# Macaron block: FP4 feed-forward, causal attention, FP4 feed-forward, with layer norms

A Trainium2 kernel in Tile, and a series of changes to it. Each change is traced through the code, then its result is given.

The kernel walks 32 pairs of 128-row tiles through layer norm, an FP4 feed-forward, causal attention and a second FP4 feed-forward, with each pair's residual held in one `xt` tile. Weights are quantised or split once on chip into `wguT`, `wdT`, `a16` and `wv16`; operands travel as high and low 16-bit halves, so that a few matmuls add up to nearly single-precision accuracy. The main loop is a software pipeline: `f1_step` runs the first feed-forward several pairs ahead, while `scores`, `exps` and `pv` handle pair n (`pv` also the second half of pair n-1), and `gu2`, `hh2` and `down2` finish older pairs. The tensor engine does the matmuls, the scalar engine activations and copies, the vector engine scaling and maxima, GPSIMD part of the layer norm, and the sync queue carries loads, stores and DMA transposes. Dependencies recorded in code order, pool slots, and explicit edges between Silu and Exp instructions order the work.

## The reference

~~~python
import numpy as np
import jax
import jax.numpy as jnp
def _softmax(x, axis=-1):
    return jax.nn.softmax(x, axis=axis)
def _gelu(x):
    return jax.nn.gelu(x, approximate=True)
def _silu(x):
    return jax.nn.silu(x)
def _sigmoid(x):
    return jax.nn.sigmoid(x)
def _layernorm(x, axis=-1, eps=1e-05):
    m = jnp.mean(x, axis=axis, keepdims=True)
    v = jnp.var(x, axis=axis, keepdims=True)
    return (x - m) / jnp.sqrt(v + eps)
def _scatter_add(tgt, idx, src, axis=0):
    return tgt.at[idx].add(src)
def _segment_sum(src, seg, n):
    return jax.ops.segment_sum(src, seg, n)
kernel_name = 'mk_macaron_d1_jaxref_r4_75b678'
def setup_inputs(seed: int=0):
    np.random.seed(seed)
    _w = jnp.asarray
    def _L0_attn_setup():
        import jax, jax.numpy as jnp
        import numpy as np
        D_MODEL = 256
        D_K = 256
        B = 4
        T = 512
        key = jax.random.key(seed)
        k_x, k_q, k_k, k_v = jax.random.split(key, 4)
        s = 1.0 / np.sqrt(D_MODEL)
        return {'x': jax.random.normal(k_x, (B, T, D_MODEL), dtype=jnp.float32), 'Wq': jax.random.normal(k_q, (D_MODEL, D_K), dtype=jnp.float32) * s, 'Wk': jax.random.normal(k_k, (D_MODEL, D_K), dtype=jnp.float32) * s, 'Wv': jax.random.normal(k_v, (D_MODEL, D_K), dtype=jnp.float32) * s}
    _L0_attn_in = _L0_attn_setup()
    def _L0_ffn_setup():
        import jax, jax.numpy as jnp
        import numpy as np
        BLOCK = 16
        _GRID = jnp.array([0.0, 0.5, 1.0, 1.5, 2.0, 3.0, 4.0, 6.0], dtype=jnp.float32)
        _MID = jnp.array([0.25, 0.75, 1.25, 1.75, 2.5, 3.5, 5.0], dtype=jnp.float32)
        def fp4_quant_dequant(x):
            shape = x.shape
            xb = x.reshape(shape[:-1] + (shape[-1] // BLOCK, BLOCK))
            scale = jnp.max(jnp.abs(xb), axis=-1, keepdims=True) / 6.0
            scale = jnp.maximum(scale, jnp.float32(1e-12))
            xn = xb / scale
            idx = jnp.searchsorted(_MID, jnp.abs(xn))
            q = _GRID[idx] * jnp.sign(xn) * scale
            return q.reshape(shape)
        def fp4_linear(x, w):
            xq = fp4_quant_dequant(x)
            wq = fp4_quant_dequant(w)
            return jnp.einsum('bsk,nk->bsn', xq, wq)
        key = jax.random.key(seed)
        k1, k2, k3, k4 = jax.random.split(key, 4)
        H, I = (256, 704)
        x = jax.random.normal(k1, (4, 1024, H), dtype=jnp.float32)
        w_gate = jax.random.normal(k2, (I, H), dtype=jnp.float32) * 0.02
        w_up = jax.random.normal(k3, (I, H), dtype=jnp.float32) * 0.02
        w_down = jax.random.normal(k4, (H, I), dtype=jnp.float32) * 0.02
        return {'x': x, 'w_gate': w_gate, 'w_up': w_up, 'w_down': w_down}
    _L0_ffn_in = _L0_ffn_setup()
    _d = {'L0_attn_x': _L0_attn_in['x'], 'L0_attn_Wq': _L0_attn_in['Wq'], 'L0_attn_Wk': _L0_attn_in['Wk'], 'L0_attn_Wv': _L0_attn_in['Wv'], 'L0_ffn_w_gate': _L0_ffn_in['w_gate'], 'L0_ffn_w_up': _L0_ffn_in['w_up'], 'L0_ffn_w_down': _L0_ffn_in['w_down']}
    _x0 = _d['L0_attn_x']
    _d['L0_attn_x'] = jax.random.normal(jax.random.fold_in(jax.random.key(seed), 1), (4, 2048, 256), dtype=_x0.dtype)
    del _x0
    return _d
def reference(L0_attn_x, L0_attn_Wq, L0_attn_Wk, L0_attn_Wv, L0_ffn_w_gate, L0_ffn_w_up, L0_ffn_w_down):
    def _L0_attn_ref(x, Wq, Wk, Wv):
        import jax, jax.numpy as jnp
        import numpy as np
        D_MODEL = 256
        D_K = 256
        B = 4
        T = 512
        Q = jnp.einsum('btd,dk->btk', x, Wq)
        K = jnp.einsum('btd,dk->btk', x, Wk)
        V = jnp.einsum('btd,dk->btk', x, Wv)
        scale = 1.0 / jnp.sqrt(jnp.asarray(D_K, dtype=x.dtype))
        scores = jnp.einsum('bqk,bsk->bqs', Q, K) * scale
        t = scores.shape[1]
        causal = jnp.triu(jnp.ones((t, t), dtype=bool), k=1)
        scores = jnp.where(causal[None, :, :], jnp.asarray(-jnp.inf, dtype=scores.dtype), scores)
        weights = jax.nn.softmax(scores, axis=-1)
        return jnp.einsum('bqs,bsk->bqk', weights, V)
    def _L0_ffn_ref(x, w_gate, w_up, w_down):
        import jax, jax.numpy as jnp
        import numpy as np
        BLOCK = 16
        _GRID = jnp.array([0.0, 0.5, 1.0, 1.5, 2.0, 3.0, 4.0, 6.0], dtype=jnp.float32)
        _MID = jnp.array([0.25, 0.75, 1.25, 1.75, 2.5, 3.5, 5.0], dtype=jnp.float32)
        def fp4_quant_dequant(x):
            shape = x.shape
            xb = x.reshape(shape[:-1] + (shape[-1] // BLOCK, BLOCK))
            scale = jnp.max(jnp.abs(xb), axis=-1, keepdims=True) / 6.0
            scale = jnp.maximum(scale, jnp.float32(1e-12))
            xn = xb / scale
            idx = jnp.searchsorted(_MID, jnp.abs(xn))
            q = _GRID[idx] * jnp.sign(xn) * scale
            return q.reshape(shape)
        def fp4_linear(x, w):
            xq = fp4_quant_dequant(x)
            wq = fp4_quant_dequant(w)
            return jnp.einsum('bsk,nk->bsn', xq, wq)
        gate = fp4_linear(x, w_gate)
        y = fp4_linear(x, w_up)
        h = jax.nn.silu(gate) * y
        return fp4_linear(h, w_down)
    x = L0_attn_x
    x = x + 0.5 * _L0_ffn_ref(_layernorm(x, axis=-1), L0_ffn_w_gate, L0_ffn_w_up, L0_ffn_w_down)
    x = x + _L0_attn_ref(_layernorm(x, axis=-1), L0_attn_Wq, L0_attn_Wk, L0_attn_Wv)
    x = x + 0.5 * _L0_ffn_ref(_layernorm(x, axis=-1), L0_ffn_w_gate, L0_ffn_w_up, L0_ffn_w_down)
    return x
_drawn_inputs = setup_inputs
def setup_inputs(seed=0):
    import zlib
    import numpy as np
    out = dict(_drawn_inputs(seed))
    spreads = {}
    factors = {}
    for name, (base, spread) in spreads.items():
        noise = np.random.default_rng([zlib.crc32(name.encode()), seed]).standard_normal(out[name].shape)
        drawn = base * np.exp(spread * noise) if base else spread * noise
        out[name] = jnp.asarray(drawn.astype(out[name].dtype))
    for name, factor in factors.items():
        out[name] = (out[name] * factor).astype(out[name].dtype)
    return out
~~~

## The kernel

This version passes the check below.

~~~python
from contextlib import ExitStack
import concourse.bass as bass
import concourse.tile as tile
from concourse import bass_isa, mybir
from concourse._compat import with_exitstack
F32 = mybir.dt.float32
F16 = mybir.dt.float16
BF16 = mybir.dt.bfloat16
I32 = mybir.dt.int32
U16 = mybir.dt.uint16
AF = mybir.ActivationFunctionType
ALU = mybir.AluOpType
AX = mybir.AxisListType
PSUM = bass.MemoryType.PSUM
P = 128
D = 256
DF = 704
BLK = 16
XB = D // BLK
HB = DF // BLK
UH = DF // 2
G = 512
TPG = G // P
PPG = G // (2 * P)
NKD = 17
PB = 8
FILL = 0
SLACK = 2
DOWN = 2.0**-14
NUDGE = 1.0 + 3.0 * 2.0**-10
ROUND = 1.5 * 2.0**32
UPB = 1.0 + 2.0**-22
FIX = 1.0 - 2.0**-21
C6 = UPB / 6.0
CLAMP = 1e-12 * UPB
EXPO = 0x7F800000
LN2 = 0.6931471805599453
def upper(ap):
    return ap.bitcast(BF16).rearrange("p (n two) -> p n two", two=2)[:, :, 1]
@with_exitstack
def macaron(ctx: ExitStack, tc: tile.TileContext, x, wqT, wkT, wv, wgu, wdn, out):
    nc = tc.nc
    V, S, T, GP, SY = nc.vector, nc.scalar, nc.tensor, nc.gpsimd, nc.sync
    B, N, _ = x.shape
    NG = N // G
    NPR = N // (2 * P)
    const = ctx.enter_context(tc.tile_pool(name="const", bufs=1))
    wguT = const.tile([P, 2, 2, 2 * DF], F16, name="wguT")
    wdT = const.tile([P, 2, NKD, P], F16, name="wdT")
    a16 = const.tile([P, 2, 2, D], F16, name="a16")
    wv16 = const.tile([P, 2, 2, D], F16, name="wv16")
    mask = const.tile([P, P], F32, name="mask")
    mhalf = const.tile([P, 2], F32, name="mhalf")
    GP.memset(mhalf, -0.5)
    GP.memset(mask, 0.0)
    GP.affine_select(
        out=mask, in_=mask, pattern=[[-1, P]], compare_op=ALU.is_ge, fill=-3.0e38,
        base=0, channel_multiplier=1,
    )
    MX_G, MX_U, MX_D, MX_V, MX_A = range(5)
    mx = const.tile([P, 5], F32, name="mx")
    ma = const.tile([P, 5], F32, name="ma")
    eb = const.tile([P, 5], F32, name="eb")
    cw = const.tile([P, 5], F32, name="cw")
    cgu = const.tile([P, 2], F32, name="cgu")
    icu = const.tile([P, 1], F32, name="icu")
    kd = const.tile([P, 1], F32, name="kd")
    ksc = const.tile([P, 2], F32, name="ksc")
    kv = const.tile([P, 1], F32, name="kv")
    def quads(lo, hi):
        while lo < hi:
            c, p0 = divmod(lo, P)
            p1 = min(p0 + {0: 128, 32: 32, 64: 64, 96: 32}[p0], p0 + hi - lo)
            yield c, p0, p1
            lo += p1 - p0
    xp = ctx.enter_context(tc.tile_pool(name="xp", bufs=2))
    fx = ctx.enter_context(tc.tile_pool(name="fx", bufs=2))
    fh = ctx.enter_context(tc.tile_pool(name="fh", bufs=2))
    sm = ctx.enter_context(tc.tile_pool(name="sm", bufs=4))
    ps_gu = ctx.enter_context(tc.tile_pool(name="ps_gu", bufs=2, space=PSUM))
    ps_sc = ctx.enter_context(tc.tile_pool(name="ps_sc", bufs=2, space=PSUM))
    ps_o = ctx.enter_context(tc.tile_pool(name="ps_o", bufs=2, space=PSUM))
    wstack = ExitStack()
    wp = wstack.enter_context(tc.tile_pool(name="wprep", bufs=1))
    gu = wp.tile([P, 11, D], F32, name="gu")
    dn = wp.tile([P, 2, DF], F32, name="dn")
    qt = wp.tile([P, 2, D], F32, name="qt")
    kt = wp.tile([P, 2, D], F32, name="kt")
    vt = wp.tile([P, 2, D], F32, name="vt")
    gbm = wp.tile([P, 11, XB], F32, name="gbm")
    dbm = wp.tile([P, 2, HB], F32, name="dbm")
    gparts = [slice(0, 3), slice(3, 6), slice(6, 9), slice(9, 11)]
    own = const.tile([P, 2, 11], F32, name="own")
    GP.memset(own, 0.0)
    for r0 in range(0, 2 * DF, UH):
        for c, p0, p1 in quads(r0, r0 + UH):
            GP.memset(own[p0:p1, (r0 // UH) % 2, c : c + 1], 1.0)
    def load_gu():
        for c in gparts:
            SY.dma_start(gu[:, c, :], wgu.rearrange("(c p) d -> p c d", p=P)[:, c, :])
    def load_rest():
        SY.dma_start(dn, wdn.rearrange("(c p) d -> p c d", p=P))
        for t, w in ((qt, wqT), (kt, wkT), (vt, wv)):
            SY.dma_start(t, w.rearrange("(c p) d -> p c d", p=P))
    def norms(k, floor):
        GP.partition_all_reduce(ma[:, k], mx[:, k], P, bass_isa.ReduceOp.max)
        V.tensor_scalar(ma[:, k], ma[:, k], floor, None, ALU.max)
        V.tensor_scalar(eb[:, k].bitcast(I32), ma[:, k].bitcast(I32), EXPO, None, ALU.bitwise_and)
        V.tensor_scalar(cw[:, k].bitcast(I32), eb[:, k].bitcast(I32), EXPO, None, ALU.bitwise_xor)
    def block_max(bm, w, nb):
        V.tensor_reduce(
            bm, w.rearrange("p r (k b) -> p r b k", b=nb), AX.X, ALU.max, apply_absolute_value=True
        )
    def quantise(w, bm, rsc, nr, nb, parts, dst, done):
        sx = wp.tile([P, nr, nb], F32, name=f"wsx{nb}")
        inv = wp.tile([P, nr, nb], F32, name=f"winv{nb}")
        f = wp.tile([P, nr, nb * BLK], F16, name=f"wf{nb}")
        V.tensor_scalar(sx, bm, C6, CLAMP, ALU.mult, ALU.max)
        for r in parts:
            V.reciprocal(inv[:, r, :], sx[:, r, :])
            n = r.stop - r.start
            rk = lambda ap: ap[:, r, :].rearrange("p r (k b) -> p r k b", b=nb)
            flat = lambda ap: ap[:, r, :].rearrange("p r n -> p (r n)")
            bc = lambda ap: ap[:, r, None, :].to_broadcast([P, n, BLK, nb])
            V.tensor_tensor(rk(w), rk(w), bc(inv), ALU.mult)
            S.activation(flat(f), upper(flat(w)), AF.Copy, scale=DOWN * NUDGE)
            fr = flat(f).bitcast(U16)
            V.tensor_scalar(fr, fr, ROUND, ROUND, ALU.add, ALU.subtract)
        V.tensor_tensor(sx, sx, rsc, ALU.mult)
        V.tensor_scalar(sx, sx, 2.0**24, None, ALU.mult)
        for r in parts:
            n = r.stop - r.start
            rk = lambda ap: ap[:, r, :].rearrange("p r (k b) -> p r k b", b=nb)
            bc = lambda ap: ap[:, r, None, :].to_broadcast([P, n, BLK, nb])
            V.tensor_tensor(rk(w), rk(f), bc(sx), ALU.mult)
            S.copy(dst[:, r, 0, :], w[:, r, :])
            ins = V.tensor_tensor(dst[:, r, 1, :], w[:, r, :], dst[:, r, 0, :], ALU.subtract)
            done(r)
        return ins
    def prepare_gu():
        rmx = wp.tile([P, 2, 11], F32, name="rmx")
        for c in gparts:
            block_max(gbm[:, c, :], gu[:, c, :], XB)
        V.tensor_reduce(rmx[:, 1, :], gbm, AX.X, ALU.max)
        V.tensor_tensor(rmx[:, 0, :], rmx[:, 1, :], own[:, 0, :], ALU.mult)
        V.tensor_tensor(rmx[:, 1, :], rmx[:, 1, :], own[:, 1, :], ALU.mult)
        V.tensor_reduce(mx[:, 0:2], rmx, AX.X, ALU.max)
        norms(slice(MX_G, MX_U + 1), 6.0 * CLAMP)
        V.tensor_scalar(cgu, eb[:, 0:2], 2.0**-20 * FIX, None, ALU.mult)
        V.reciprocal(icu, cgu[:, 1:2])
        V.tensor_scalar(icu, icu, CLAMP, None, ALU.mult)
        rsc = wp.tile([P, 11], F32, name="rsc")
        V.tensor_scalar(rsc, own[:, 1, :], cw[:, 1:2], None, ALU.mult)
        V.scalar_tensor_tensor(rsc, own[:, 0, :], cw[:, 0:1], rsc, ALU.mult, ALU.add)
        gn = wp.tile([P, 11, 2, D], F16, name="gn")
        def done(r):
            for c in range(r.start, r.stop):
                SY.dma_start_transpose(
                    wguT[:, :, :, c * P : (c + 1) * P].rearrange("p a b t -> p (a b) t"),
                    gn[:, c, :, :].rearrange("p a d -> p (a d)"),
                )
        return quantise(gu, gbm, rsc[:, :, None].to_broadcast([P, 11, XB]), 11, XB, gparts, gn, done)
    def prepare_dn():
        block_max(dbm, dn, HB)
        V.tensor_reduce(mx[:, MX_D : MX_D + 1], dbm, AX.XY, ALU.max)
        norms(slice(MX_D, MX_D + 1), 6.0 * CLAMP)
        V.tensor_tensor(kd, cgu[:, 1:2], eb[:, MX_D : MX_D + 1], ALU.mult)
        V.tensor_scalar(kd, kd, 2.0**-21 * FIX, None, ALU.mult)
        dq = wp.tile([P, 2, 2, DF], F16, name="dq")
        tail = DF - 5 * P
        def done(r):
            m = r.start
            de = wp.tile([P, 2, P], F16, name="de", bufs=2)
            for a in range(2):
                S.copy(de[:, a, :tail], dq[:, m, a, 5 * P :])
                S.copy(de[:, a, tail:], dq[:, m, a, : P - tail])
            SY.dma_start_transpose(wdT[:, m, 0:5, :], dq[:, m, 0, : 5 * P])
            SY.dma_start_transpose(wdT[:, m, 5:10, :], dq[:, m, 1, : 5 * P])
            SY.dma_start_transpose(wdT[:, m, 10:12, :], de.rearrange("p a t -> p (a t)"))
            SY.dma_start_transpose(wdT[:, m, 12:17, :], dq[:, m, 0, P - tail :])
        rsc = cw[:, MX_D : MX_D + 1, None].to_broadcast([P, 2, HB])
        quantise(dn, dbm, rsc, 2, HB, [slice(0, 1), slice(1, 2)], dq, done)
    def prepare_attn():
        at = wp.tile([P, 2, D], F32, name="at")
        for m in range(2):
            pa = ps_o.tile([P, 512], F32, name="po")
            for c in range(2):
                T.matmul(pa[:, :D], qt[:, c, m * P : (m + 1) * P], kt[:, c, :], start=c == 0, stop=c == 1)
            S.copy(at[:, m, :], pa[:, :D])
        V.tensor_reduce(mx[:, MX_V : MX_V + 1], vt, AX.XY, ALU.max, apply_absolute_value=True)
        V.tensor_reduce(mx[:, MX_A : MX_A + 1], at, AX.XY, ALU.max, apply_absolute_value=True)
        norms(slice(MX_V, MX_A + 1), 1e-30)
        V.tensor_scalar(ksc[:, 0:1], eb[:, MX_A : MX_A + 1], 2.0**-21, None, ALU.mult)
        V.tensor_scalar(ksc[:, 1:2], eb[:, MX_A : MX_A + 1], -(2.0**-21), None, ALU.mult)
        V.tensor_scalar(kv, eb[:, MX_V : MX_V + 1], 2.0**-6, None, ALU.mult)
        c13 = wp.tile([P, 2], F32, name="c13")
        V.tensor_scalar(c13, cw[:, MX_V : MX_A + 1], 2.0**12, None, ALU.mult)
        for w16, w, k in ((wv16, vt, 0), (a16, at, 1)):
            S.activation(w16[:, 0, :, :], w, AF.Copy, scale=c13[:, k : k + 1])
            V.scalar_tensor_tensor(w16[:, 1, :, :], w, c13[:, k : k + 1], w16[:, 0, :, :], ALU.mult, ALU.subtract)
    def layernorm(xt, sums, pre):
        nm = sm.tile([P, 2], F32, name=f"{pre}nm")
        sq = sm.tile([P, 2], F32, name=f"{pre}sq")
        xc = fx.tile([P, 2, D], F32, name="xc", bufs=4)
        junk = fx.tile([P, D], BF16, name=f"{pre}junk", bufs=1)
        S.activation(nm, sums, AF.Copy, scale=-1.0 / D)
        for j in range(2):
            S.activation(xc[:, j, :], xt[:, j, :], AF.Identity, bias=nm[:, j : j + 1])
            S.activation(junk, xc[:, j, :], AF.Square, accum_out=sq[:, j : j + 1])
        ve = sm.tile([P, 2], F32, name=f"{pre}ve")
        rs = sm.tile([P, 2], F32, name=f"{pre}rs")
        r2 = sm.tile([P, 2], F32, name=f"{pre}r2")
        GP.tensor_scalar(ve, sq, 1.0 / D, 1e-5, ALU.mult, ALU.add)
        GP.tensor_tensor(rs, ve, mhalf, ALU.pow)
        GP.tensor_tensor(r2, rs, rs, ALU.mult)
        GP.tensor_tensor(r2, r2, ve, ALU.mult)
        GP.tensor_scalar(r2, r2, -0.5, 1.5, ALU.mult, ALU.add)
        GP.tensor_tensor(rs, rs, r2, ALU.mult)
        return xc, rs
    def ffn_x(xc, rs):
        bm = sm.tile([P, 2, XB], F32, name="xbm")
        V.tensor_reduce(
            bm, xc.rearrange("p j (k b) -> p j b k", b=XB), AX.X, ALU.max, apply_absolute_value=True
        )
        sx = sm.tile([P, 2, XB], F32, name="xs")
        inv = sm.tile([P, 2, XB], F32, name="xinv")
        sh = sm.tile([P, 2, XB], BF16, name="xsh")
        sl = sm.tile([P, 2, XB], F16, name="xsl")
        rb = rs[:, :, None].to_broadcast([P, 2, XB])
        V.tensor_tensor(sx, bm, rb, ALU.mult)
        V.tensor_scalar(sx, sx, C6, CLAMP, ALU.mult, ALU.max)
        V.reciprocal(inv, sx)
        V.tensor_tensor(inv, inv, rb, ALU.mult)
        S.activation(sh, sx, AF.Copy, scale=2.0**23)
        V.scalar_tensor_tensor(sl, sx, 2.0**23, sh, ALU.mult, ALU.subtract)
        xk = xc.rearrange("p j (k b) -> p j k b", b=XB)
        V.tensor_tensor(xk, xk, inv[:, :, None, :].to_broadcast([P, 2, BLK, XB]), ALU.mult)
        f = fx.tile([P, 2, D], F16, name="xf")
        fl = f.rearrange("p j d -> p (j d)")
        S.activation(fl, upper(xc.rearrange("p j d -> p (j d)")), AF.Copy, scale=DOWN * NUDGE)
        V.tensor_scalar(fl.bitcast(U16), fl.bitcast(U16), ROUND, ROUND, ALU.add, ALU.subtract)
        q = fx.tile([P, 2, 2, BLK, XB], F16, name="xq", bufs=1)
        gk = f.rearrange("p j (k b) -> p j k b", b=XB)
        for a, sc in ((0, sh), (1, sl)):
            V.tensor_tensor(q[:, :, a], gk, sc[:, :, None, :].to_broadcast([P, 2, BLK, XB]), ALU.mult)
        qT = fx.tile([P, 8, P], F16, name="xqT")
        SY.dma_start_transpose(qT, q.rearrange("p j h k b -> p (j h k b)"))
        return qT
    def ffn_gu(qT):
        h = fh.tile([P, 2, DF], F32, name="h")
        for j in range(2):
            for u in range(2):
                pu = ps_gu.tile([P, 2, 512], F32, name="pu")
                for s in range(2):
                    c0 = (2 * u + s) * UH
                    for c in range(2):
                        for a in range(2):
                            T.matmul(
                                pu[:, s, :UH], qT[:, 4 * j + c, :], wguT[:, a, c, c0 : c0 + UH],
                                start=c == 0 and a == 0, stop=False,
                            )
                    for c in range(2):
                        T.matmul(
                            pu[:, s, :UH], qT[:, 4 * j + 2 + c, :], wguT[:, 0, c, c0 : c0 + UH],
                            start=False, stop=c == 1,
                        )
                sg = fh.tile([P, UH], F32, name="sg")
                silu(S.activation(sg, pu[:, 0, :UH], AF.Silu, scale=cgu[:, 0:1]))
                V.tensor_tensor(h[:, j, u * UH : (u + 1) * UH], sg, pu[:, 1, :UH], ALU.mult)
        return h
    def ffn_h(h):
        bm = sm.tile([P, 2, HB], F32, name="hbm")
        sx = sm.tile([P, 2, HB], F32, name="hs")
        inv = sm.tile([P, 2, HB], F32, name="hinv")
        sh = sm.tile([P, 2, HB], BF16, name="hsh")
        sl = sm.tile([P, 2, HB], F16, name="hsl")
        mt = sm.tile([P, 1], F32, name="hmt")
        et = sm.tile([P, 1], F32, name="het")
        pt = sm.tile([P, 1], F32, name="hpt")
        for j in range(2):
            V.tensor_reduce(
                bm[:, j], h[:, j].rearrange("p (k b) -> p b k", b=HB), AX.X, ALU.max, apply_absolute_value=True
            )
        V.tensor_scalar(sx, bm, C6, icu, ALU.mult, ALU.max, accum_out=mt)
        V.reciprocal(inv, sx)
        for j in range(2):
            hk = h[:, j].rearrange("p (k b) -> p k b", b=HB)
            V.tensor_tensor(hk, hk, inv[:, j, None, :].to_broadcast([P, BLK, HB]), ALU.mult)
        V.tensor_scalar(et.bitcast(I32), mt.bitcast(I32), EXPO, None, ALU.bitwise_and)
        V.tensor_scalar(pt.bitcast(I32), et.bitcast(I32), EXPO, None, ALU.bitwise_xor)
        S.activation(pt, pt, AF.Copy, scale=2.0**22)
        S.activation(sh, sx, AF.Copy, scale=pt)
        V.scalar_tensor_tensor(sl, sx, pt, sh, ALU.mult, ALU.subtract)
        S.activation(et, et, AF.Copy, scale=kd)
        f = fh.tile([P, 2, DF], F16, name="hf", bufs=1)
        fl = f.rearrange("p j n -> p (j n)")
        S.activation(fl, upper(h.rearrange("p j n -> p (j n)")), AF.Copy, scale=DOWN * NUDGE)
        V.tensor_scalar(fl.bitcast(U16), fl.bitcast(U16), ROUND, ROUND, ALU.add, ALU.subtract)
        q = fh.tile([P, 2, 2, BLK, HB], F16, name="hq", bufs=1)
        gk = f.rearrange("p j (k b) -> p j k b", b=HB)
        for a, sc in ((0, sh), (1, sl)):
            V.tensor_tensor(q[:, :, a], gk, sc[:, :, None, :].to_broadcast([P, 2, BLK, HB]), ALU.mult)
        hT = fh.tile([P, 2, 11, P], F16, name="hT", bufs=3)
        for j in range(2):
            SY.dma_start_transpose(hT[:, j, :, :], q[:, j].rearrange("p h k b -> p (h k b)"))
        return hT, et
    chunks = [(i, i) for i in range(5)] + [(i, 5 + i) for i in range(5)]
    chunks += [(5, 10), (5, 11)] + [(6 + i, 12 + i) for i in range(5)]
    def ffn_down(hT, et, xt, sums):
        for j in range(2):
            po = ps_o.tile([P, 512], F32, name="po")
            for n, (a, b) in enumerate(chunks):
                T.matmul(
                    po[:, :D].rearrange("p (m o) -> p m o", m=2), hT[:, j, a, :], wdT[:, :, b, :],
                    start=n == 0, stop=n == NKD - 1,
                )
            V.scalar_tensor_tensor(
                xt[:, j, :], po[:, :D], et, xt[:, j, :], ALU.mult, ALU.add, accum_out=sums[:, j : j + 1]
            )
    def attn_x(xc, rs, h0, xT):
        r11 = sm.tile([P, 2], F32, name="r11")
        GP.tensor_scalar(r11, rs, 2.0**11, None, ALU.mult)
        xs = fx.tile([P, 2, 2, D], F16, name="xs", bufs=1)
        for j in range(2):
            S.activation(xs[:, j, 0, :], xc[:, j, :], AF.Copy, scale=r11[:, j : j + 1])
            V.scalar_tensor_tensor(
                xs[:, j, 1, :], xc[:, j, :], r11[:, j : j + 1], xs[:, j, 0, :], ALU.mult, ALU.subtract
            )
            t = h0 + j
            SY.dma_start_transpose(
                xT[:, :, :, t * P : (t + 1) * P].rearrange("p a b t -> p (a b) t"),
                xs[:, j].rearrange("p a d -> p (a d)"),
            )
    def attn_vy(h0, xT, vv, y16):
        for t in range(h0, h0 + 2):
            pv = ps_o.tile([P, 512], F32, name="po")
            for n, (xh, wh) in enumerate(((0, 0), (0, 1), (1, 0))):
                for c in range(2):
                    T.matmul(
                        pv[:, :D], xT[:, xh, c, t * P : (t + 1) * P], wv16[:, wh, c, :],
                        start=n == 0 and c == 0, stop=n == 2 and c == 1,
                    )
            S.activation(vv[:, t, 0, :D], pv[:, :D], AF.Copy, scale=2.0**-18)
            V.scalar_tensor_tensor(vv[:, t, 1, :D], pv[:, :D], 2.0**-18, vv[:, t, 0, :D], ALU.mult, ALU.subtract)
        cols = slice(h0 * P, (h0 + 2) * P)
        py = ps_o.tile([P, 2, D], F32, name="po")
        for m in range(2):
            for n, (ah, xh) in enumerate(((0, 0), (0, 1), (1, 0))):
                for c in range(2):
                    T.matmul(
                        py[:, m, :], a16[:, ah, c, m * P : (m + 1) * P], xT[:, xh, c, cols],
                        start=n == 0 and c == 0, stop=n == 2 and c == 1,
                    )
        S.activation(y16[:, 0], py, AF.Copy, scale=2.0**-18)
        V.scalar_tensor_tensor(y16[:, 1], py, 2.0**-18, y16[:, 0], ALU.mult, ALU.subtract)
    def attn_scores(q, j, xts, y16):
        L = (q + 1) * P
        sc = ap_.tile([P, N], F32, name="sc")
        mc = sm.tile([P, NG + 1], F32, name="mc")
        k = 0
        for s0 in range(0, L, G):
            w = min(G, L - s0)
            ps = ps_sc.tile([P, 512], F32, name="ps")
            for n, (yh, xh) in enumerate(((0, 0), (0, 1), (1, 0))):
                for dc in range(2):
                    T.matmul(
                        ps[:, :w], y16[:, yh, dc, j * P : (j + 1) * P], xts[s0 // G][:, xh, dc, :w],
                        start=n == 0 and dc == 0, stop=n == 2 and dc == 1,
                    )
            f = w if s0 + w < L else w - P
            if f:
                V.tensor_scalar(
                    sc[:, s0 : s0 + f], ps[:, :f], 1.0, None, ALU.mult, ALU.max, accum_out=mc[:, k : k + 1]
                )
                k += 1
            if f < w:
                V.tensor_tensor_reduce(
                    sc[:, L - P : L], ps[:, f:w], mask, 1.0, -3.0e38, ALU.add, ALU.max, accum_out=mc[:, k : k + 1]
                )
                k += 1
        nb = sm.tile([P, 1], F32, name="nb")
        mr = mc[:, 0:1]
        if k > 1:
            mr = sm.tile([P, 1], F32, name="mr")
            V.tensor_reduce(mr, mc[:, :k], AX.X, ALU.max)
        V.tensor_scalar(nb, mr, ksc[:, 1:2], 15.0 * LN2, ALU.mult, ALU.add)
        return sc, nb
    def attn_exp(q, sc, nb):
        L = (q + 1) * P
        softexp(S.activation(sc[:, :L], sc[:, :L], AF.Exp, bias=nb, scale=ksc[:, 0:1]))
        pTs = []
        for s0 in range(0, L // P, PB):
            n = min(PB, L // P - s0)
            pp = ap_.tile([P, 2, PB * P], F16, name="pp", bufs=2)
            pT = ap_.tile([P, 2, PB, P], F16, name="pT", bufs=4)
            es = sc[:, s0 * P : (s0 + n) * P]
            S.copy(pp[:, 0, : n * P], es)
            V.tensor_tensor(pp[:, 1, : n * P], es, pp[:, 0, : n * P], ALU.subtract)
            if n == PB:
                SY.dma_start_transpose(pT.rearrange("p a s q -> p (a s) q"), pp.rearrange("p a s -> p (a s)"))
            else:
                for hl in range(2):
                    SY.dma_start_transpose(pT[:, hl, :n, :], pp[:, hl, : n * P])
            pTs.append(pT)
        return pTs
    def attn_pv(q, pTs, vvs, xt, sums):
        nblk = q + 1
        po = ps_o.tile([P, 512], F32, name="po")
        for s in range(nblk):
            v = vvs[s // TPG]
            pT = pTs[s // PB]
            sb = s % TPG
            i = s % PB
            T.matmul(po[:, : D + 1], pT[:, 0, i, :], v[:, sb, 0, : D + 1], start=s == 0, stop=False)
            T.matmul(po[:, :D], pT[:, 0, i, :], v[:, sb, 1, :D], start=False, stop=False)
            T.matmul(po[:, : D + 1], pT[:, 1, i, :], v[:, sb, 0, : D + 1], start=False, stop=s == nblk - 1)
        rc = sm.tile([P, 1], F32, name="rc")
        V.reciprocal(rc, po[:, D : D + 1])
        V.tensor_tensor(rc, rc, kv, ALU.mult)
        V.scalar_tensor_tensor(xt, po[:, :D], rc, xt, ALU.mult, ALU.add, accum_out=sums)
    last = {"silu": None, "exp": [None] * SLACK}
    def nosync(ins, before):
        if before is not None:
            tc.add_manual_dep(
                ins.ins, before.ins.name,
                mybir.DependencyInfo(mybir.DependencyClass.NoSync, mybir.DependencyReason.DATA),
                reason="activation tables",
            )
    def silu(ins):
        nosync(ins, last["exp"][-SLACK])
        last["silu"] = ins
    def softexp(ins):
        nosync(ins, last["silu"])
        last["exp"].append(ins)
    prs = [(b, p) for b in range(B) for p in range(NPR)]
    nn = len(prs)
    xt, s1, s2, y16s, ln1, lna, ln2, qT1, qT2, h1, h2, hT1, hT2, scs, pTs, xts, vvs = ({} for _ in range(17))
    def rows(ap, n):
        b, p = prs[n]
        return ap[b, p * 2 * P : (p + 1) * 2 * P, :].rearrange("(j p) d -> p j d", p=P)
    def load(n):
        xt[n] = xp.tile([P, 2, D], F32, name="xt", bufs=12)
        SY.dma_start(xt[n], rows(x, n))
    def ln_first(n):
        s0 = sm.tile([P, 2], F32, name="s0")
        junk = fx.tile([P, D], BF16, name="xjunk", bufs=1)
        for j in range(2):
            S.activation(junk, xt[n][:, j, :], AF.Copy, accum_out=s0[:, j : j + 1])
        ln1[n] = layernorm(xt[n], s0, "f")
    def down1(n):
        s1[n] = sm.tile([P, 2], F32, name="s1")
        ffn_down(*hT1.pop(n), xt[n], s1[n])
    def lnattn(n):
        k = n // PPG
        if n % PPG == 0:
            xts[k] = kvp.tile([P, 2, 2, G], F16, name="xT")
            vvs[k] = kvp.tile([P, TPG, 2, D + 2], F16, name="vv")
            GP.memset(vvs[k][:, :, 0, D : D + 1], 1.0)
        attn_x(*layernorm(xt[n], s1[n], "a"), (n % PPG) * 2, xts[k])
    def vy(n):
        k = n // PPG
        y16s[n] = ap_.tile([P, 2, 2, 2 * P], F16, name="y16", bufs=3)
        attn_vy((n % PPG) * 2, xts[k], vvs[k], y16s[n])
    def ks(n):
        b, p = prs[n]
        return [b * NG + i for i in range(p // PPG + 1)]
    def scores(n, j):
        q = 2 * prs[n][1] + j
        scs[n, j] = attn_scores(q, j, [xts[k] for k in ks(n)], y16s[n])
    def exps(n, j):
        pTs[n, j] = attn_exp(2 * prs[n][1] + j, *scs.pop((n, j)))
    def pv(n, j):
        if j == 0:
            s2[n] = sm.tile([P, 2], F32, name="s2")
        attn_pv(2 * prs[n][1] + j, pTs.pop((n, j)), [vvs[k] for k in ks(n)], xt[n][:, j, :], s2[n][:, j : j + 1])
    def down2(n):
        s3 = sm.tile([P, 2], F32, name="s3")
        ffn_down(*hT2.pop(n), xt[n], s3)
        SY.dma_start(rows(out, n), xt[n])
    def at(n, f, *a):
        if 0 <= n < nn:
            f(n, *a)
    def x1(n):
        qT1[n] = ffn_x(*ln1.pop(n))
    def x2(n):
        qT2[n] = ffn_x(*ln2.pop(n))
    def gu1(n):
        h1[n] = ffn_gu(qT1.pop(n))
    def gu2(n):
        h2[n] = ffn_gu(qT2.pop(n))
    def hh1(n):
        hT1[n] = ffn_h(h1.pop(n))
    def hh2(n):
        hT2[n] = ffn_h(h2.pop(n))
    def lnlast(n):
        ln2[n] = layernorm(xt[n], s2[n], "g")
    f1 = iter(range(nn))
    def f1_step():
        m = next(f1, None)
        if m is None:
            return
        at(m + 2, load)
        at(m + 1, ln_first)
        gu1(m)
        hh1(m)
        at(m - 1, down1)
        at(m + 1, x1)
        if m == nn - 1:
            down1(m)
    load(0)
    load_gu()
    load(1)
    load_rest()
    ln_first(0)
    x1(0)
    with tc.issue_after(prepare_gu().ins):
        next(f1)
        load(2)
        ln_first(1)
        gu1(0)
        x1(1)
        prepare_dn()
        hh1(0)
        f1_step()
        prepare_attn()
    wstack.close()
    kvp = ctx.enter_context(tc.tile_pool(name="kvp", bufs=5))
    ap_ = ctx.enter_context(tc.tile_pool(name="ap", bufs=2))
    for n in range(-2, nn + 4):
        at(n, scores, 0)
        at(n - 2, x2)
        f1_step()
        at(n, exps, 0)
        at(n - 1, pv, 1)
        at(n + 2, lnattn)
        at(n + 2, vy)
        at(n, scores, 1)
        at(n - 1, lnlast)
        at(n - 2, gu2)
        at(n - 3, down2)
        if n < FILL:
            f1_step()
        at(n, exps, 1)
        at(n - 2, hh2)
        at(n, pv, 0)
def _blocked(a, axis):
    import numpy as np
    a = np.moveaxis(np.asarray(a), axis, -1)
    s = a.shape
    a = a.reshape(s[:-1] + (s[-1] // BLK, BLK)).swapaxes(-1, -2).reshape(s)
    return np.ascontiguousarray(np.moveaxis(a, -1, axis))
def _unblocked(a):
    import numpy as np
    s = a.shape
    return np.ascontiguousarray(a.reshape(s[:-1] + (BLK, s[-1] // BLK)).swapaxes(-1, -2).reshape(s))
def layout(L0_attn_x, L0_attn_Wq, L0_attn_Wk, L0_attn_Wv, L0_ffn_w_gate, L0_ffn_w_up, L0_ffn_w_down):
    import numpy as np
    wg = _blocked(_blocked(L0_ffn_w_gate, 0), 1)
    wu = _blocked(_blocked(L0_ffn_w_up, 0), 1)
    return {
        "x": _blocked(L0_attn_x, 2),
        "wqT": np.ascontiguousarray(_blocked(L0_attn_Wq, 0).T),
        "wkT": np.ascontiguousarray(_blocked(L0_attn_Wk, 0).T),
        "wv": _blocked(_blocked(L0_attn_Wv, 0), 1),
        "wgu": np.concatenate([wg[:UH], wu[:UH], wg[UH:], wu[UH:]]),
        "wdn": _blocked(_blocked(L0_ffn_w_down, 0), 1),
    }
def kernel(**inputs):
    import concourse.bacc as bacc
    from concourse.bass_utils import run_bass_kernel_spmd
    arrays = layout(**inputs)
    nc = bacc.Bacc("TRN2", target_bir_lowering=False, num_devices=1)
    aps = {k: nc.dram_tensor(k, a.shape, F32, kind="ExternalInput").ap() for k, a in arrays.items()}
    out = nc.dram_tensor("out", arrays["x"].shape, F32, kind="ExternalOutput").ap()
    with tile.TileContext(nc, schedule_with_timeline_sim=True) as tc:
        macaron(tc, out=out, **aps)
    r = run_bass_kernel_spmd(nc, [arrays], core_ids=[0])
    return _unblocked(r.results[0]["out"])
~~~

## The check

Each version is built for the chip and then run in the instruction-level simulator with its race detector on. The run must end, and the outputs must be finite and agree with the reference within bounds. A version can fail by a data race (a PSUM bank conflict among them), a semaphore race, a deadlock, NaN or inf, wrong values, a read of memory that it has not written, or a refusal by the build. The simulator fills memory that was never written with NaN and refuses most reads of bytes that still belong to an earlier tile. Tile gives a tile its slot at its first write; tiles of one tag take their slots in the order in which the code first writes them, while other ready work may be reordered; a deadlock over slots is found when the kernel is built.

## Change 1, to the kernel above

~~~diff
--- before.py
+++ after.py
@@ -24,8 +24,7 @@
 PPG = G // (2 * P)
 NKD = 17
 PB = 8
-FILL = 0
-SLACK = 2
+FILL = 1
 DOWN = 2.0**-14
 NUDGE = 1.0 + 3.0 * 2.0**-10
 ROUND = 1.5 * 2.0**32
@@ -277,15 +276,11 @@
         mt = sm.tile([P, 1], F32, name="hmt")
         et = sm.tile([P, 1], F32, name="het")
         pt = sm.tile([P, 1], F32, name="hpt")
-        for j in range(2):
-            V.tensor_reduce(
-                bm[:, j], h[:, j].rearrange("p (k b) -> p b k", b=HB), AX.X, ALU.max, apply_absolute_value=True
-            )
+        V.tensor_reduce(bm, h.rearrange("p j (k b) -> p j b k", b=HB), AX.X, ALU.max, apply_absolute_value=True)
         V.tensor_scalar(sx, bm, C6, icu, ALU.mult, ALU.max, accum_out=mt)
         V.reciprocal(inv, sx)
-        for j in range(2):
-            hk = h[:, j].rearrange("p (k b) -> p k b", b=HB)
-            V.tensor_tensor(hk, hk, inv[:, j, None, :].to_broadcast([P, BLK, HB]), ALU.mult)
+        hk = h.rearrange("p j (k b) -> p j k b", b=HB)
+        V.tensor_tensor(hk, hk, inv[:, :, None, :].to_broadcast([P, 2, BLK, HB]), ALU.mult)
         V.tensor_scalar(et.bitcast(I32), mt.bitcast(I32), EXPO, None, ALU.bitwise_and)
         V.tensor_scalar(pt.bitcast(I32), et.bitcast(I32), EXPO, None, ALU.bitwise_xor)
         S.activation(pt, pt, AF.Copy, scale=2.0**22)
@@ -300,7 +295,7 @@
         gk = f.rearrange("p j (k b) -> p j k b", b=HB)
         for a, sc in ((0, sh), (1, sl)):
             V.tensor_tensor(q[:, :, a], gk, sc[:, :, None, :].to_broadcast([P, 2, BLK, HB]), ALU.mult)
-        hT = fh.tile([P, 2, 11, P], F16, name="hT", bufs=3)
+        hT = fh.tile([P, 2, 11, P], F16, name="hT")
         for j in range(2):
             SY.dma_start_transpose(hT[:, j, :, :], q[:, j].rearrange("p h k b -> p (h k b)"))
         return hT, et
@@ -418,7 +413,7 @@
         V.reciprocal(rc, po[:, D : D + 1])
         V.tensor_tensor(rc, rc, kv, ALU.mult)
         V.scalar_tensor_tensor(xt, po[:, :D], rc, xt, ALU.mult, ALU.add, accum_out=sums)
-    last = {"silu": None, "exp": [None] * SLACK}
+    last = {"silu": None, "exp": None}
     def nosync(ins, before):
         if before is not None:
             tc.add_manual_dep(
@@ -427,11 +422,11 @@
                 reason="activation tables",
             )
     def silu(ins):
-        nosync(ins, last["exp"][-SLACK])
+        nosync(ins, last["exp"])
         last["silu"] = ins
     def softexp(ins):
         nosync(ins, last["silu"])
-        last["exp"].append(ins)
+        last["exp"] = ins
     prs = [(b, p) for b in range(B) for p in range(NPR)]
     nn = len(prs)
     xt, s1, s2, y16s, ln1, lna, ln2, qT1, qT2, h1, h2, hT1, hT2, scs, pTs, xts, vvs = ({} for _ in range(17))
@@ -459,7 +454,7 @@
         attn_x(*layernorm(xt[n], s1[n], "a"), (n % PPG) * 2, xts[k])
     def vy(n):
         k = n // PPG
-        y16s[n] = ap_.tile([P, 2, 2, 2 * P], F16, name="y16", bufs=3)
+        y16s[n] = ap_.tile([P, 2, 2, 2 * P], F16, name="y16")
         attn_vy((n % PPG) * 2, xts[k], vvs[k], y16s[n])
     def ks(n):
         b, p = prs[n]
@@ -526,18 +521,18 @@
     wstack.close()
     kvp = ctx.enter_context(tc.tile_pool(name="kvp", bufs=5))
     ap_ = ctx.enter_context(tc.tile_pool(name="ap", bufs=2))
-    for n in range(-2, nn + 4):
+    for n in range(-1, nn + 4):
         at(n, scores, 0)
         at(n - 2, x2)
         f1_step()
         at(n, exps, 0)
         at(n - 1, pv, 1)
-        at(n + 2, lnattn)
-        at(n + 2, vy)
+        at(n - 3, down2)
+        at(n + 1, lnattn)
+        at(n + 1, vy)
         at(n, scores, 1)
         at(n - 1, lnlast)
         at(n - 2, gu2)
-        at(n - 3, down2)
         if n < FILL:
             f1_step()
         at(n, exps, 1)
~~~

The change lowers `hT` and `y16` to two buffers, folds `ffn_h`'s loops, drops `SLACK`, sets `FILL` to 1, and moves `down2`, `lnattn`, `vy` and the loop start. Two things are to be checked: whether every `hT` write finds a slot that `down1` or `down2` can free without waiting on that write, and whether `s1[n]` and `y16[n]` are filled before `lnattn` and `scores` read them.

`hh1` and `hh2` share two `hT` slots. The written-out step m=0 and `f1_step` with m=1 run before the loop; `f1_step` then runs twice each at n=-1 and n=0, and after that with m=n+5. The `hT` writes come as pair n+4, pair n-3 (`hh2` in trip n-1), pair n+5. Both slots are held at the third, and `down1(n+4)` stands after `hh1(n+5)` in the code. Its matmuls read `hT1[n+4]` and `wdT`; its `po` and `s1` slots come from work traced earlier, `lnattn(n)` in trip n-1 among it. It reads nothing of pair n+5, so it runs while that write waits. `hh2(n-2)` stands after `down1(n+4)` and `down2(n-3)`. The last step, m=31 at n=26, adds `down1(31)`; its `s1` slot waits for `lnattn(27)`, traced later in that trip, which reads no `hT` tile.

`lnattn(n+1)` in trip n reads `s1[n+1]`. `down1(0)` belongs to m=1, before the loop; `down1(1)` and `down1(2)` to trip -1; every later one to a trip at least two before its reader. `vy(0)` runs at n=-1, and each `vy(n+1)` precedes trip n+1's `scores`. `y16[n+1]` takes the slot of `y16[n-1]`, last read by `scores(n-1, 1)` one trip earlier. Both are filled in time.

Verdict: it passes the check.

Result: the version passed the check.

## Change 2, on top of change 1

~~~diff
--- before.py
+++ after.py
@@ -24,7 +24,8 @@
 PPG = G // (2 * P)
 NKD = 17
 PB = 8
-FILL = 1
+FILL = 0
+SLACK = 2
 DOWN = 2.0**-14
 NUDGE = 1.0 + 3.0 * 2.0**-10
 ROUND = 1.5 * 2.0**32
@@ -413,7 +414,7 @@
         V.reciprocal(rc, po[:, D : D + 1])
         V.tensor_tensor(rc, rc, kv, ALU.mult)
         V.scalar_tensor_tensor(xt, po[:, :D], rc, xt, ALU.mult, ALU.add, accum_out=sums)
-    last = {"silu": None, "exp": None}
+    last = {"silu": None, "exp": [None] * SLACK}
     def nosync(ins, before):
         if before is not None:
             tc.add_manual_dep(
@@ -422,11 +423,11 @@
                 reason="activation tables",
             )
     def silu(ins):
-        nosync(ins, last["exp"])
+        nosync(ins, last["exp"][-SLACK])
         last["silu"] = ins
     def softexp(ins):
         nosync(ins, last["silu"])
-        last["exp"] = ins
+        last["exp"].append(ins)
     prs = [(b, p) for b in range(B) for p in range(NPR)]
     nn = len(prs)
     xt, s1, s2, y16s, ln1, lna, ln2, qT1, qT2, h1, h2, hT1, hT2, scs, pTs, xts, vvs = ({} for _ in range(17))
~~~

The change sets `FILL` to 0 and orders each `silu` after the second most recent exponential instead of the latest. Two things are to be checked: whether the edges that `silu` and `softexp` add form no cycle with the waits for `pu`, `sc` and `hT` slots, and whether `down1` has written `s1[n]` and `xt[n]` before `lnattn` reads them with one fewer early `f1_step`.

`silu` calls `nosync(ins, last["exp"][-SLACK])` and `softexp` calls `nosync(ins, last["silu"])`; both name instructions already traced, and a `None` entry adds no edge. A third `pu` waits for the Silu and multiply of the first, two rounds back in `ffn_gu`. A third `sc` waits for the `attn_exp` of the first. All of these point backward in the code. One wait points forward: with m=n+4, `hT1[n+4]` finds both slots held by `hT1[n+3]` and `hT2[n-3]`, and `down1(n+3)` stands after it. `down1(n+3)` contains no Silu or Exp and needs only work traced before `hh1(n+4)`, so no circle closes.

With `FILL = 0` the extra `f1_step` runs only at n=-1. `down1(0)` is traced before the loop, `down1(1)` and `down1(2)` in trip -1, and `down1(n+3)` in each trip n from 0 to 27, with `down1(31)` added in trip 27. `lnattn(n+1)` in trip n therefore reads a pair whose `down1` was traced in an earlier trip or before the loop. One `V.scalar_tensor_tensor` per half writes both `xt` and `sums`, so both reads depend on that write.

Verdict: it passes the check.

Result: the version passed the check.

## Change 3, on top of change 2

~~~diff
--- before.py
+++ after.py
@@ -24,7 +24,7 @@
 PPG = G // (2 * P)
 NKD = 17
 PB = 8
-FILL = 0
+FILL = 1
 SLACK = 2
 DOWN = 2.0**-14
 NUDGE = 1.0 + 3.0 * 2.0**-10
@@ -296,7 +296,7 @@
         gk = f.rearrange("p j (k b) -> p j k b", b=HB)
         for a, sc in ((0, sh), (1, sl)):
             V.tensor_tensor(q[:, :, a], gk, sc[:, :, None, :].to_broadcast([P, 2, BLK, HB]), ALU.mult)
-        hT = fh.tile([P, 2, 11, P], F16, name="hT")
+        hT = fh.tile([P, 2, 11, P], F16, name="hT", bufs=3)
         for j in range(2):
             SY.dma_start_transpose(hT[:, j, :, :], q[:, j].rearrange("p h k b -> p (h k b)"))
         return hT, et
~~~

The change sets `FILL` to 1, so the first feed-forward stage runs one pair further ahead, and gives `hT` a third buffer. Two things are to be checked: whether the four `s1` and twelve `xt` slots serve the longer lead up to the final `down1` without a circular wait, and whether the third `hT` buffer fits in SBUF beside the pools opened after `wstack.close()`.

From n=1 on, `f1_step` runs m=n+5. `load(n+7)` takes an `xt` slot while pairs n-3 to n+6 are unstored, making 11 of 12; it can reuse `xt[n-5]`, stored in trip n-2. `down1(n+4)` makes `s1` live for pairs n+1 to n+4, four of four, because `lnattn(n)` read `s1[n]` in trip n-1. The last step, m=31 at n=26, calls `down1(30)` and `down1(31)`, so the fifth `s1` waits for `s1[27]`. Its only reader is `S.activation(nm, sums, AF.Copy, scale=-1.0 / D)` in `lnattn(27)`. `down1(31)` may hold both `po` slots meanwhile, but that activation touches no PSUM and needs only `down1(27)` and an old `nm` slot. No circle forms.

One `hT` buffer is 2·11·128·2 = 5,632 bytes per partition. In bytes, `const` takes 24,992, `xp` 24,576, `fx` 20,480, `fh` with three `hT` 39,424 and `sm` 11,264. `wstack.close()` returns the preparation tiles; `kvp` adds 41,120 and `ap` 45,056. The sum is 206,912, under the 208 KiB (212,992) that the Trainium skill's SBUF page gives as roughly usable.

Verdict: it passes the check.

Result: the version passed the check.

## Change 4, on top of change 1

~~~diff
--- before.py
+++ after.py
@@ -94,13 +94,12 @@
     for r0 in range(0, 2 * DF, UH):
         for c, p0, p1 in quads(r0, r0 + UH):
             GP.memset(own[p0:p1, (r0 // UH) % 2, c : c + 1], 1.0)
-    def load_gu():
+    def load_weights():
         for c in gparts:
-            SY.dma_start(gu[:, c, :], wgu.rearrange("(c p) d -> p c d", p=P)[:, c, :])
-    def load_rest():
-        SY.dma_start(dn, wdn.rearrange("(c p) d -> p c d", p=P))
+            S.dma_start(gu[:, c, :], wgu.rearrange("(c p) d -> p c d", p=P)[:, c, :])
+        S.dma_start(dn, wdn.rearrange("(c p) d -> p c d", p=P))
         for t, w in ((qt, wqT), (kt, wkT), (vt, wv)):
-            SY.dma_start(t, w.rearrange("(c p) d -> p c d", p=P))
+            S.dma_start(t, w.rearrange("(c p) d -> p c d", p=P))
     def norms(k, floor):
         GP.partition_all_reduce(ma[:, k], mx[:, k], P, bass_isa.ReduceOp.max)
         V.tensor_scalar(ma[:, k], ma[:, k], floor, None, ALU.max)
@@ -133,9 +132,8 @@
             bc = lambda ap: ap[:, r, None, :].to_broadcast([P, n, BLK, nb])
             V.tensor_tensor(rk(w), rk(f), bc(sx), ALU.mult)
             S.copy(dst[:, r, 0, :], w[:, r, :])
-            ins = V.tensor_tensor(dst[:, r, 1, :], w[:, r, :], dst[:, r, 0, :], ALU.subtract)
+            V.tensor_tensor(dst[:, r, 1, :], w[:, r, :], dst[:, r, 0, :], ALU.subtract)
             done(r)
-        return ins
     def prepare_gu():
         rmx = wp.tile([P, 2, 11], F32, name="rmx")
         for c in gparts:
@@ -158,7 +156,7 @@
                     wguT[:, :, :, c * P : (c + 1) * P].rearrange("p a b t -> p (a b) t"),
                     gn[:, c, :, :].rearrange("p a d -> p (a d)"),
                 )
-        return quantise(gu, gbm, rsc[:, :, None].to_broadcast([P, 11, XB]), 11, XB, gparts, gn, done)
+        quantise(gu, gbm, rsc[:, :, None].to_broadcast([P, 11, XB]), 11, XB, gparts, gn, done)
     def prepare_dn():
         block_max(dbm, dn, HB)
         V.tensor_reduce(mx[:, MX_D : MX_D + 1], dbm, AX.XY, ALU.max)
@@ -503,21 +501,15 @@
         if m == nn - 1:
             down1(m)
     load(0)
-    load_gu()
+    load_weights()
     load(1)
-    load_rest()
     ln_first(0)
     x1(0)
-    with tc.issue_after(prepare_gu().ins):
-        next(f1)
-        load(2)
-        ln_first(1)
-        gu1(0)
-        x1(1)
-        prepare_dn()
-        hh1(0)
-        f1_step()
-        prepare_attn()
+    prepare_gu()
+    f1_step()
+    prepare_dn()
+    f1_step()
+    prepare_attn()
     wstack.close()
     kvp = ctx.enter_context(tc.tile_pool(name="kvp", bufs=5))
     ap_ = ctx.enter_context(tc.tile_pool(name="ap", bufs=2))
~~~

The change issues the weight loads from the scalar queue through `load_weights`, removes `issue_after`, and replaces the unrolled first step with `f1_step` calls around `prepare_dn`. Two things are to be checked: whether `wdT` is fully written before `down1(0)` reads it, and whether every constant that `hh1(0)` reads, `icu` and `kd` among them, is written earlier in the code.

The first `f1_step` takes m=0, where `at(m - 1, down1)` has index -1 and does nothing. `prepare_dn` comes next, and its `done` transposes fill `wdT` chunks 0:5, 5:10, 10:12 and 12:17 for both values of `m`, all 17. `down1(0)` is called by the second `f1_step`, m=1, after every one of those writes is traced, so its read of `wdT` is ordered.

`hh1(0)` is called inside the first `f1_step`. In `ffn_h` the line `V.tensor_scalar(sx, bm, C6, icu, ALU.mult, ALU.max, accum_out=mt)` reads `icu`, which `prepare_gu` has already written. Further down, `S.activation(et, et, AF.Copy, scale=kd)` reads `kd`. Its only writers are `V.tensor_tensor(kd, cgu[:, 1:2], eb[:, MX_D : MX_D + 1], ALU.mult)` and the `V.tensor_scalar` after it, both in `prepare_dn`, traced once that step has returned. The read has no earlier write to depend on, and the write is ordered behind it. The activation takes its scale from bytes of `kd` that were never written; on a chip, leftover bytes would scale pair 0's down projection.

Verdict: it reads memory that it has not written, or goes out of bounds.

Result: the version read memory that it had not written, or went out of bounds.

~~~text
RuntimeError: Attempt to read data for sbuf tensor kd_75 (id: 18) accessed memory that's uninitialized
~~~
